# A change to a kernel

A Trainium2 kernel in raw Bass. Each change is traced through the code before it is run; then its result is given, and at the end why.

## The reference

~~~python
import numpy as np
import jax
import jax.numpy as jnp
def _softmax(x, axis=-1):
    return jax.nn.softmax(x, axis=axis)
def _gelu(x):
    return jax.nn.gelu(x, approximate=True)
def _silu(x):
    return jax.nn.silu(x)
def _sigmoid(x):
    return jax.nn.sigmoid(x)
def _layernorm(x, axis=-1, eps=1e-5):
    m = jnp.mean(x, axis=axis, keepdims=True)
    v = jnp.var(x, axis=axis, keepdims=True)
    return (x - m) / jnp.sqrt(v + eps)
def _scatter_add(tgt, idx, src, axis=0):
    return tgt.at[idx].add(src)
def _segment_sum(src, seg, n):
    return jax.ops.segment_sum(src, seg, n)
kernel_name = 'mk_adj_resnorm_d1_adj_256_fcae62'
def setup_inputs(seed: int = 0):
    np.random.seed(seed)
    _w = jnp.asarray
    def _rec_inputs():
        import jax
        import jax.numpy as jnp
        _gk = jax.random.key(seed)
        x = -0.0002928 + 1 * jax.random.normal(jax.random.fold_in(_gk, 1), (8, 2048, 256), jnp.float32)
        _a = jax.random.bernoulli(jax.random.fold_in(_gk, 2), 0.015625, (8, 2048, 2048))
        _a = jnp.logical_or(_a, jnp.swapaxes(_a, -1, -2))
        _a = jnp.logical_or(_a, jnp.eye(2048, dtype=bool))
        adj = _a.astype(jnp.int32)
        return x, adj
    x, adj = _rec_inputs()
    def _L0_gnn_setup():
        import jax, jax.numpy as jnp
        import numpy as np
        ALPHA = 0.2
        NEG_INF = -9000000000000000.0
        key = jax.random.key(seed)
        k1, k2, k3, k4 = jax.random.split(key, 4)
        B, N, D = (8, 2048, 256)
        h = jax.random.normal(k1, (B, N, D), dtype=jnp.float32)
        adj = jax.random.randint(k2, (B, N, N), 0, 2, dtype=jnp.int32)
        W = jax.random.normal(k3, (D, D), dtype=jnp.float32) * (1.0 / np.sqrt(D))
        a = jax.random.normal(k4, (2 * D, 1), dtype=jnp.float32) * 0.05
        return {'h': h, 'adj': adj, 'W': W, 'a': a}
    _L0_gnn_all = _L0_gnn_setup()
    _L0_gnn_in = {k: v for k, v in _L0_gnn_all.items() if k in ('W', 'a', )}
    del _L0_gnn_all
    return {
        "x": x,
        "adj": adj,
        "L0_gnn_W": _L0_gnn_in["W"],
        "L0_gnn_a": _L0_gnn_in["a"],
    }
def reference(x, adj, L0_gnn_W, L0_gnn_a):
    import jax
    import jax.numpy as jnp
    def _L0_gnn_ref(h, adj, W, a):
        import jax, jax.numpy as jnp
        import numpy as np
        ALPHA = 0.2
        NEG_INF = -9000000000000000.0
        Wh = jnp.einsum('bnd,od->bno', h, W)
        D = Wh.shape[-1]
        a1, a2 = (a[:D, 0], a[D:, 0])
        s1 = Wh @ a1
        s2 = Wh @ a2
        e = jax.nn.leaky_relu(s1[:, :, None] + s2[:, None, :], negative_slope=ALPHA)
        e = jnp.where(adj > 0, e, NEG_INF)
        attention = jax.nn.softmax(e, axis=-1)
        h_prime = jnp.einsum('bij,bjd->bid', attention, Wh)
        return h_prime
    x = _layernorm(x + _L0_gnn_ref(x, adj, L0_gnn_W, L0_gnn_a), axis=-1)
    return x
_drawn_inputs = setup_inputs
def setup_inputs(seed=0):
    import zlib
    import numpy as np
    out = dict(_drawn_inputs(seed))
    spreads = {}
    factors = {}
    for name, (base, spread) in spreads.items():
        noise = np.random.default_rng([zlib.crc32(name.encode()), seed]).standard_normal(out[name].shape)
        drawn = base * np.exp(spread * noise) if base else spread * noise
        out[name] = jnp.asarray(drawn.astype(out[name].dtype))
    for name, factor in factors.items():
        out[name] = (out[name] * factor).astype(out[name].dtype)
    return out
~~~

## The kernel

This version passes the check below. Parts that the changes do not touch are left out, as marked.

~~~python
import math
from contextlib import ExitStack
import concourse.bass as bass
from concourse import mybir
P = 128
ALPHA = 0.2
NEG_INF = -9.0e15
LN_EPS = 1e-5
SCORE_BOUND = 6.0
VAR_MIN, VAR_MAX = 1e-3, 256.0
XW_SCALE = 64.0
WH_SCALE = XW_SCALE * XW_SCALE
# ... lines 13 to 28 left out
QE, CE, DE = range(3)
NX = 3
# ... lines 31 to 39 left out
def gat_kernel(nc, x, adj, W, a, out):
    B, N, D = x.shape
    KB = D // P
    NT = N // P
    R = 4
    GR = R * P
    GN = N // GR
    TQ = 4
    QC = TQ * P
    DV = D + 1
    NM = NX + D
    NG = NM + 2
    STEPS = B * NT
    GROUPS = B * GN
# ... lines 54 to 57 left out
    s1_dram = nc.dram_tensor("s1_rows", [GROUPS, GR], F32, kind="Internal").ap()
    with ExitStack() as ctx:
        def sb(name, shape, dt=F32):
            return ctx.enter_context(nc.sbuf_tensor(name, shape, dt))
        def psum(name, shape, dt=F32):
            return ctx.enter_context(nc.psum_tensor(name, shape, dt))
        def sem(name):
            return ctx.enter_context(nc.semaphore(name))
        ident = sb("ident", [P, P])
# ... lines 67 to 70 left out
        adj_q = sb("adj_q", [P, TQ, R, QC], I32)
        mask = sb("mask", [P, N])
        w = sb("w", [P, 2, NT, GR])
        s1r = sb("s1r", [P, 2, GR])
        xg = sb("xg", [P, 2, R, D])
        xr = sb("xr", [P, 2, R, D])
        wt_hl = sb("wt_hl", [P, 2, KB, NM], F16)
        xT = sb("xT", [P, 2, 2, KB, P], F16)
        yb = sb("yb", [P, 2, R, D])
        dj = sb("dj", [P, 2])
        qc = sb("qc", [P, STEPS, 2])
        words = sb("words", [P, STEPS, 2])
        down = sb("down", [P, 4, 2])
# ... lines 84 to 90 left out
        nb = sb("nb", [P, 2])
        code = sb("code", [P, 2, 2 * P], I32)
        bits = sb("bits", [P, 4], I32)
        consts = sb("consts", [P, 6])
        ok = sb("ok", [P, 2, R])
        all_ok = sb("all_ok", [P, 4])
        in_range = sb("in_range", [P, 2, STEPS, 2])
        verdict = sb("verdict", [P, 1], I32)
        ones = sb("ones", [P, P])
        g_st = sb("g_st", [P, 16])
        spare = sb("spare", [P, 4])
# ... lines 102 to 108 stand in the diff
        ident_ok = sem("ident_ok")
        wt_ps = sem("wt_ps")
        wt_ok = sem("wt_ok")
        consts_ok = sem("consts_ok")
        adj_in = [sem(f"adj_in{i}") for i in range(TQ)]
        x_in = [sem(f"x_in{i}") for i in range(2)]
        x_first = [sem(f"x_first{i}") for i in range(2)]
        xr_in = [sem(f"xr_in{i}") for i in range(2)]
        row_ps = sem("row_ps")
        s1_out = [sem(f"s1_out{i}") for i in range(2)]
        s1_in = [sem(f"s1_in{i}") for i in range(2)]
        stored = [sem(f"stored{i}") for i in range(2)]
        mask_ok = sem("mask_ok")
        folded = sem("folded")
        code_ok = sem("code_ok")
        codeT_ps = sem("codeT_ps")
        edges_ok = sem("edges_ok")
        w_ok = sem("w_ok")
        xT_ps = sem("xT_ps")
        xT_hi_ok = sem("xT_hi_ok")
        xT_ok = sem("xT_ok")
        wt_hi_ok = sem("wt_hi_ok")
        wt_lo_ok = sem("wt_lo_ok")
        wh_ps = sem("wh_ps")
        ext_ok = sem("ext_ok")
        dj_ok = sem("dj_ok")
        hi_ok = sem("hi_ok")
        lo_ok = sem("lo_ok")
        acc_ps = sem("acc_ps")
        words_ok = sem("words_ok")
        y_ok = sem("y_ok")
# ... lines 140 to 169 left out
        hi_chain = sem("hi_chain")
        U0, A0, B0 = 2, 1, 1
        g_x = xg[:, 0, 0]
        g_xT = s1r[:, 0, 0:KB * P].rearrange("p (k n) -> p k n", k=KB)
        g_wh = v[:].rearrange("p b t k d -> p (b t k d)").bitcast(F32)[:, 0:NT * NG].rearrange("p (t d) -> p t d", t=NT)
        g_adj = adj_q[:, 0].rearrange("p r j -> p (r j)")
        g_s2, g_m, g_e = [adj_q[:, i].rearrange("p r j -> p (r j)").bitcast(F32) for i in (1, 2, 3)]
        g_pT = w[:, 0].rearrange("p t q -> p (t q)")[:, 0:N].rearrange("p (t q) -> p t q", t=NT)
        g_xr, g_y, g_sq, g_out = xr[:, 0, 0], yb[:, 0, 0], yb[:, 0, 1], yb[:, 1, 0]
        g_ps_t = acc + [ps_c, ps_e]
        g_s2_dram = s1_dram.rearrange("(b g) c -> b (g c)", b=B)
        word_half = words[:].bitcast(F16).rearrange("p s (k h) -> p s k h", h=2)
        w_half = w[:].bitcast(F16).rearrange("p g t (i h) -> p g t h i", h=2)
        LOW, HIGH = 0, 1
        bytes_of = mask[:].bitcast(U8)
# ... lines 185 to 187 left out
        edge_bytes = ps_e[:].bitcast(U8)
        HI, LO = 0, 1
        block = ctx.enter_context(nc.Block())
        class At:
            def __init__(self, b, gp, gpar, c, par):
# ... lines 193 to 219 stand in the diff
            with nc.allow_non_contiguous_dma("512 words once"):
                sp.dma_start(a_sb[:], a.rearrange("(h c p) one -> p h (c one)", h=2, p=P)).then_inc(w_in, 16)
            def known(*values):
                for value in values:
                    if not isinstance(value, int):
                        sp.compute_val(value)
            def x_rows(X):
                return xf[bass.ds(X * GR, GR), :].rearrange("(c p) d -> p c d", p=P)
            def load_quad(X, c, masks):
                src = adjf[bass.ds(X * GR, GR), c * QC:(c + 1) * QC].rearrange("(p r) j -> p r j", r=R)
# ... lines 230 to 232 left out
            sp.dma_start(xg[:, 0], x_rows(0)).then_inc(x_in[0], 16)
            sp.dma_start(xg[:, 1], x_rows(1)).then_inc(x_in[1], 16)
            for i in range(2):
                sp.dma_start(xr[:, i], x_rows(2 + i)).then_inc(x_first[i], 16)
            for c in range(4):
                load_quad(0, c, 0)
            sp.wait_ge(xT_ps, 4)
            sp.dma_start(xg[:, 0], x_rows(4)).then_inc(x_in[0], 16)
            for c in range(3):
# ... lines 242 to 272 stand in the diff
                        k = b * NT + t
                        rows = xf[bass.ds(k * P, P), :]
                        known(k + 1, rows.offset * 4)
                        sp.wait_ge(g_xT_ps, k + 1)
                        sp.dma_start(g_x, rows).then_inc(g_x_in, 16)
                    row = g_s2_dram[bass.ds(b, 1), :]
                    known((b + 1) * NT + 1, row.offset * 4)
                    sp.wait_ge(g_wh_ok, (b + 1) * NT + 1)
# ... lines 281 to 285 left out
                    with sp.Fori(0, NT) as t:
                        k = b * NT + t
                        rows, arows, orows = xf[bass.ds(k * P, P), :], adjf[bass.ds(k * P, P), :], outf[bass.ds(k * P, P), :]
# ... lines 289 to 295 left out
                sp.wait_ge(g_stored, B * NT * 16 + 16)
            sp.wait_ge(verdict_ok, 1)
# ... lines 298 to 300 left out
        def _(pool):
            nc.gpsimd.memset(ident[:], 0.0).then_inc(ident_zero, 1)
            pool.wait_ge(ident_zero, 1)
            nc.gpsimd.affine_select(out=ident[:], in_=ident[:], compare_op=ALU.not_equal, fill=1.0, base=0,
# ... lines 305 to 324 stand in the diff
                    wait(pool, o_ok, s - 1)
                    wait(pool, pool_chain, s * K + 1)
                    nc.gpsimd.tensor_tensor(rs[:, i:i + 1], ve[:, i:i + 1], consts[:, 1:2], ALU.pow).then_inc(pool_chain, 1)
                    wait(pool, pool_chain, s * K + 2)
# ... lines 329 to 335 stand in the diff
            pe.wait_ge(w_in, 32)
            for kb in range(KB):
                for ob in range(KB):
                    mm = pe.transpose(acc[0][:, kb * D + ob * P:kb * D + (ob + 1) * P],
                                      w_sb[:, ob, kb * P:(kb + 1) * P], ident[:])
            mm.then_inc(acc_ps, A0)
            for kb in range(KB):
                for ob in range(KB):
                    mm = pe.matmul(acc[1][:, 2 * kb:2 * kb + 2], w_sb[:, ob, kb * P:(kb + 1) * P],
# ... lines 345 to 354 stand in the diff
                for i in range(2):
# ... lines 356 to 408 stand in the diff
                with pe.Fori(0, B) as b:
                    with pe.Fori(0, NT) as t:
# ... lines 411 to 417 stand in the diff
                        for kb in range(KB):
                            mm = pe.matmul(ps_w[0][:, 0:NG], g_xT[:, kb, :], wt[:, kb, :],
                                           start=(kb == 0), stop=(kb == KB - 1))
                        mm.then_inc(g_wh_ps, 1)
                    with pe.Fori(0, NT) as t:
                        k = b * NT + t
                        pe.wait_ge(g_p_ok, k + 1)
                        for j in range(NT):
                            mm = pe.transpose(g_ps_t[j // TQ][:, j % TQ * P:(j % TQ + 1) * P],
                                              g_e[:, j * P:(j + 1) * P], ident[:])
                        mm.then_inc(g_pT_ps, 1)
# ... lines 429 to 435 stand in the diff
            with pe.If(pe.value_load(verdict[0:1, 0:1], min_val=0, max_val=1) != 0):
                general()
        @block.scalar
        def _(act):
            act.wait_ge(consts_ok, 13)
            nc.scalar.activation(spare[:, 0:1], consts[:, 0:1], ACT.Exp)
            act.wait_ge(wt_ps, 1)
            nc.scalar.activation(wt[:, :, NX:NM], acc[0][:, 0:KB * D].rearrange("p (k o) -> p k o", k=KB), ACT.Copy)
            sc12 = acc[1][:, 0:2 * KB].rearrange("p (k o) -> p k o", k=KB)
# ... lines 445 to 456 stand in the diff
                group = at.G if last >= 0 else at.G - 1
                k = at.s - back + 1
                wait(act, rs_ok, k)
                nc.scalar.activation(yb[:, slot, c], yb[:, slot, c], ACT.Identity,
                                     bias=nb[:, c % 2:c % 2 + 1], scale=rs[:, c % 2:c % 2 + 1]).then_inc(o_ok, 1)
                if c == 3:
# ... lines 463 to 510 stand in the diff
            def general():
                with act.Fori(0, B * NT) as k:
                    act.wait_ge(g_e_ok, k + 1)
                    nc.scalar.activation(g_e, g_e, ACT.Exp, bias=g_st[:, 1:2],
                                         accum_out=g_st[:, 2:3]).then_inc(g_p_ok, 1)
                    act.wait_ge(g_var_ok, k + 1)
                    nc.scalar.activation(g_st[:, 12:13], g_st[:, 11:12], ACT.Sqrt).then_inc(g_std_ok, 1)
# ... lines 518 to 521 left out
        def _(dve):
# ... lines 523 to 526 left out
            nc.vector.memset(consts[:, 4:5], LOG_Q).then_inc(consts_ok, 1)
            nc.vector.memset(down[:], ROUND_DOWN).then_inc(consts_ok, 1)
            nc.vector.memset(consts[:, 5:6], -0.5).then_inc(consts_ok, 1)
            nc.vector.memset(bits[:, 0:1].bitcast(U8), 1).then_inc(consts_ok, 1)
            for k in range(1, 4):
                nc.vector.memset(bits[:, k:k + 1], k).then_inc(consts_ok, 1)
            for i in range(2):
                nc.vector.memset(ps_w[i][:, NM:NM + 1], WH_SCALE).then_inc(consts_ok, 1)
            nc.vector.memset(ok[:], 1.0).then_inc(stored[0], 16)
# ... lines 536 to 560 stand in the diff
                    i = self.i
                    wait(dve, acc_ps, self.k + A0)
                    self.rd = link(nc.vector.reciprocal(rd[:, i:i + 1], acc[i][:, D:DV]))
                def residual(self):
                    i, at = self.i, self.at
                    if self.c == 0:
                        wait(dve, xr_in[self.slot], 32 * at.b + 16 * at.gp + 16)
                        wait(dve, stored[self.slot], 32 * at.b + 16 * at.gp + 16)
# ... lines 569 to 588 left out
            def first_mask(slot):
                dve.wait_ge(adj_in[slot], 16)
                nc.vector.tensor_scalar(
                    bytes_of[:, slot * QC * R:(slot + 1) * QC * R].rearrange("p (j r) -> p r j", r=R),
                    adj_q[:, slot], 0, 1.0, ALU.is_gt, ALU.mult).then_inc(mask_ok, 1)
            def fold(pair, half):
                wait(dve, mask_ok, pair * 2 + 2)
                nc.vector.scalar_tensor_tensor(out=quarters[:, half, 0::2], in0=quarters[:, half, 1::2],
                                               scalar=bits[:, 1:2], in1=quarters[:, half, 0::2],
                                               op0=ALU.logical_shift_left, op1=ALU.bitwise_or).then_inc(folded, 1)
            def pack(pair, half):
                wait(dve, folded, pair + 1)
                wait(dve, codeT_ps, pair - 1)
                nc.vector.scalar_tensor_tensor(out=code[:, half], in0=quarters[:, half, 2],
                                               scalar=bits[:, 2:3], in1=quarters[:, half, 0],
                                               op0=ALU.logical_shift_left, op1=ALU.bitwise_or).then_inc(code_ok, 1)
            def unpack(c, pair, m):
                wait(dve, codeT_ps, pair + 1)
                wait(dve, w_ok, m)
                for i in range(2):
                    k = c % 2 * 2 + i
                    if k == 0:
                        last = nc.vector.tensor_scalar(edge_words[:, i], codeT[:, c // 2], bits[:, 0:1], None,
                                                       ALU.bitwise_and)
                    else:
                        last = nc.vector.tensor_scalar(edge_words[:, i], codeT[:, c // 2], bits[:, k:k + 1], bits[:, 0:1],
                                                       ALU.logical_shift_right, ALU.bitwise_and)
                last.then_inc(edges_ok, 1)
            def neighbours(c, first):
                wait(dve, words_ok, first + c + 1)
                return link(nc.vector.tensor_scalar(cq[:, c % 2], words[:, bass.ds((first + c) * TQ, TQ), 1],
                                                    1.0, None, ALU.mult))
            def weights(c, m, slot, quad):
                wait(dve, edges_ok, m + 1)
                wait(dve, dve_chain, quad)
                for j in range(TQ):
                    last = nc.vector.scalar_tensor_tensor(out=w[:, slot, c * TQ + j], in0=s1r[:, slot],
                                                          scalar=cq[:, c % 2, j:j + 1],
# ... lines 627 to 655 stand in the diff
                        rows.variance()
# ... lines 657 to 679 stand in the diff
            rows.moments()
            rows.variance()
            rows.check()
            flat = [in_range[:, i].rearrange("p s c -> p (s c)") for i in range(2)]
            nc.vector.memset(ones[:], 1.0).then_inc(ok_all_chain, 1)
            nc.vector.tensor_scalar(in_range[:, 0], qc[:], Q_MAX, None, ALU.is_lt).then_inc(ok_all_chain, 1)
            dve.wait_ge(ok_all_chain, 2)
            nc.vector.scalar_tensor_tensor(out=in_range[:, 1], in0=qc[:], scalar=Q_MIN, in1=in_range[:, 0],
                                           op0=ALU.is_gt, op1=ALU.mult).then_inc(ok_all_chain, 1)
# ... lines 689 to 695 left out
            nc.vector.tensor_scalar(verdict[:], ps_w[0][:, 0:1], P - 0.5, None, ALU.is_lt).then_inc(verdict_ok, 1)
            def general():
                CH = 11
                for i in range(2):
                    dve.wait_ge(stored[i], GROUPS // 2 * 16 + 16)
                for i, free in enumerate((g_xT_ps, g_wh_ok, g_mask_ok, g_res_ok)):
                    nc.vector.memset(g_st[:, i:i + 1], 0.0).then_inc(free, 1)
                nc.vector.memset(g_st[:, 4:5], 0.0).then_inc(g_stored, 16)
                with dve.Fori(0, B) as b:
# ... lines 705 to 711 stand in the diff
                          .then_inc(g_wh_ok, 1)
                    with dve.Fori(0, NT) as t:
                        k = b * NT + t
                        n = [0]
# ... lines 716 to 731 left out
                        nc.vector.tensor_scalar(g_st[:, 1:2], g_st[:, 0:1], -1.0, None, ALU.mult).then_inc(g_e_ok, 1)
                        dve.wait_ge(g_pT_ps, k + 1)
                        for j in range(NT // TQ):
                            cp = nc.vector.tensor_copy(g_pT[:, j * TQ:(j + 1) * TQ].rearrange("p t q -> p (t q)"),
                                                       g_ps_t[j][:])
                        cp.then_inc(g_pT_ok, 1)
                        dve.wait_ge(g_p_ok, k + 1)
# ... lines 739 to 745 stand in the diff
                        link(nc.vector.tensor_scalar(g_st[:, 10:11], g_st[:, 4:5], 1.0 / D, None, ALU.mult))
                        link(nc.vector.tensor_scalar(g_y, g_y, g_st[:, 10:11], None, ALU.subtract))
                        link(nc.vector.scalar_tensor_tensor(out=g_sq, in0=g_y, scalar=1.0 / D, in1=g_y,
                                                            op0=ALU.mult, op1=ALU.mult, accum_out=g_st[:, 5:6]))
                        nc.vector.tensor_scalar(g_st[:, 11:12], g_st[:, 5:6], LN_EPS, None, ALU.add).then_inc(g_var_ok, 1)
# ... lines 751 to 753 left out
                        nc.vector.tensor_scalar(g_out, g_y, g_st[:, 13:14], None, ALU.mult).then_inc(g_y_ok, 1)
# ... lines 755 to 774 left out
~~~

## The check

Each version is built for the chip and then run in the instruction-level simulator with its race detector on. The run must end, and the outputs must be finite and agree with the reference within bounds. A version can fail by a data race, a semaphore race, a deadlock, NaN or inf, wrong values, a read of memory that it has not written, or a refusal by the build. The simulator fills memory that was never written with NaN and refuses most reads of bytes that still belong to an earlier tile.

## Change 1, to the kernel above

~~~diff
--- before.py
+++ after.py
@@ -102,7 +102,7 @@
         ps_c = psum("ps_c", [P, 512])
         ps_e = psum("ps_e", [P, 512])
         acc = [psum(f"acc{i}", [P, 512]) for i in range(2)]
-        ps_x = psum("ps_x", [P, 512])
+        ps_x = [psum(f"ps_x{i}", [P, 512]) for i in range(2)]
         ps_w = [psum(f"ps_w{i}", [P, 512]) for i in range(2)]
         w_in = sem("w_in")
         ident_zero = sem("ident_zero")
@@ -193,27 +193,19 @@
                 self.b, self.gp, self.gpar, self.c, self.par = b, gp, gpar, c, par
                 self.G = b * GN + gp * 2 + gpar
                 self.s = self.G * 4 + c
-                last = isinstance(b, int) and isinstance(gp, int)
-                G = self.G if last else 0
-                self.main = not (last and self.G < 0)
-                self.after_first = not last or self.s > 0
-                self.proj = not last or G + 4 < GROUPS
-                self.xpose = not last or self.s + 17 < STEPS
-                self.s1_out = not last or -3 <= G < GROUPS - 3
-                self.split = not last or 0 <= G < GROUPS - 1
-                self.row = last and self.s == -11
-                self.first_masks = {-12: 1, -11: 2, -7: 3, -4: 4}.get(self.s) if last else None
-                self.first_fold = {-10: 0, -4: 1}.get(self.s) if last else None
-                self.first_pair = {-9: 0, -3: 1}.get(self.s) if last else None
-                self.first_quad = {-9: 0, -6: 1, -3: 2, -1: 3}.get(self.s) if last else None
-                self.fold = c % 2 == 1 and (not last or TQ <= self.s + 5 < STEPS)
-                self.mask = not last or TQ <= self.s + 7 < STEPS
+                self.after_first = self.s > 0
+                self.proj = self.G + 4 < GROUPS
+                self.xpose = self.s + 17 < STEPS
+                self.s1_out = self.G < GROUPS - 3
+                self.split = self.G < GROUPS - 1
+                self.fold = c % 2 == 1 and self.s + 5 < STEPS
+                self.mask = self.s + 7 < STEPS
         def wait(eng, s, value):
             if not isinstance(value, int) or value > 0:
                 eng.wait_ge(s, value)
-        def run(eng, group):
-            for g in range((B + 1) * GN):
-                group(g // GN - 1, g % GN // 2, g % 2, (g // GN + 1) % 2)
+        def run(group):
+            for g in range(GROUPS):
+                group(g // GN, g % GN // 2, g % 2, g // GN % 2)
         @block.sync
         def _(sp):
             sp.dma_start(w_sb[:], W.rearrange("(c p) k -> p c k", p=P)).then_inc(w_in, 16)
@@ -242,31 +234,25 @@
                 load_quad(1, c, c + 1)
             def group(b, gp, gpar, par):
                 G = b * GN + gp * 2 + gpar
-                static = isinstance(G, int)
-                if not static or -1 <= G < GROUPS - 2:
+                if -1 <= G < GROUPS - 2:
                     src = s1_dram[bass.ds(G + 2, 1), :].broadcast_to([P, GR])
-                    known(src.offset * 4, 32 * b + 16 * gp + 32, G * 4 + 4)
                     wait(sp, s1_out[gpar], 32 * b + 16 * gp + 32)
                     wait(sp, w_ok, G * 4 + 4)
                     sp.dma_start(s1r[:, gpar], src).then_inc(s1_in[gpar], 16)
-                if not static or 0 <= G <= GROUPS - 5:
-                    src = x_rows(min(G + 5, GROUPS - 1) if static else G + 5)
-                    known(G * 4 + 16, src.offset * 4)
+                if 0 <= G < GROUPS - 5:
                     wait(sp, xT_ps, G * 4 + 16)
-                    sp.dma_start(xg[:, (gpar + 1) % 2], src).then_inc(x_in[(gpar + 1) % 2], 16)
+                    sp.dma_start(xg[:, (gpar + 1) % 2], x_rows(G + 5)).then_inc(x_in[(gpar + 1) % 2], 16)
                 for c in range(4):
                     X, slot = (G + 2, 3) if c == 0 else (G + 3, c - 1)
-                    if not static or G >= -1 and X < GROUPS:
+                    if X < GROUPS:
                         load_quad(X, slot, G * 4 + c + 8)
-                    if c == 1 and (not static or -1 <= G < GROUPS - 1):
-                        src = x_rows(G + 1)
-                        known(src.offset * 4, G * 4 + B0)
+                    if c == 1 and G < GROUPS - 1:
                         wait(sp, bn_ok, G * 4 + B0)
-                        if static and G < 1:
+                        if G < 1:
                             sp.wait_ge(xT_ps, G * 4 + 16)
-                        sp.dma_start(xr[:, (gpar + 1) % 2], src).then_inc(xr_in[(gpar + 1) % 2], 16)
-            for g in range((B + 1) * GN):
-                group(g // GN - 1, g % GN // 2, g % 2, (g // GN + 1) % 2)
+                        sp.dma_start(xr[:, (gpar + 1) % 2], x_rows(G + 1)).then_inc(xr_in[(gpar + 1) % 2], 16)
+            group(-1, 1, 1, 1)
+            run(group)
             def general():
                 with sp.Fori(0, B) as b:
                     with sp.Fori(0, NT) as t:
@@ -305,20 +291,20 @@
                                     pattern=[[-1, P]], channel_multiplier=1).then_inc(ident_ok, 1)
             pool.wait_ge(consts_ok, 13)
             K = 3
+            def four_words(X):
+                wait(pool, ext_ok, X * 4 + 4)
+                four = qc[:, bass.ds(X * 4, 4), :]
+                nc.gpsimd.tensor_tensor(word_half[:, bass.ds(X * 4, 4), :, HIGH], four,
+                                        down[:], ALU.mult).then_inc(hi_chain, 1)
+                wait(pool, hi_chain, X + 1)
+                nc.gpsimd.tensor_tensor(word_half[:, bass.ds(X * 4, 4), :, LOW], four,
+                                        word_half[:, bass.ds(X * 4, 4), :, HIGH],
+                                        ALU.subtract).then_inc(words_ok, 1)
             def group(b, gp, gpar, par):
                 for c in range(4):
                     at = At(b, gp, gpar, c, par)
                     if c == 2 and at.proj:
-                        wait(pool, ext_ok, at.G * 4 + 20)
-                        four = qc[:, bass.ds(at.G * 4 + 16, 4), :]
-                        nc.gpsimd.tensor_tensor(word_half[:, bass.ds(at.G * 4 + 16, 4), :, HIGH], four,
-                                                down[:], ALU.mult).then_inc(hi_chain, 1)
-                        wait(pool, hi_chain, at.G + 5)
-                        nc.gpsimd.tensor_tensor(word_half[:, bass.ds(at.G * 4 + 16, 4), :, LOW], four,
-                                                word_half[:, bass.ds(at.G * 4 + 16, 4), :, HIGH],
-                                                ALU.subtract).then_inc(words_ok, 1)
-                    if not at.main:
-                        continue
+                        four_words(at.G + 4)
                     i, s = c % 2, at.s
                     wait(pool, bn_ok, s + 1 + B0)
                     nc.gpsimd.tensor_tensor(ve[:, i:i + 1], mv[:, gpar, c, 1:2], consts[:, 0:1], ALU.add).then_inc(pool_chain, 1)
@@ -329,7 +315,9 @@
                     nc.gpsimd.tensor_tensor(nm[:, i:i + 1], mv[:, gpar, c, 0:1], rs[:, i:i + 1], ALU.mult).then_inc(pool_chain, 1)
                     wait(pool, pool_chain, s * K + 3)
                     nc.gpsimd.tensor_tensor(nb[:, i:i + 1], consts[:, 2:3], nm[:, i:i + 1], ALU.subtract).then_inc(rs_ok, 1)
-            run(pool, group)
+            for X in range(GN):
+                four_words(X)
+            run(group)
         @block.tensor
         def _(pe):
             pe.wait_ge(ident_ok, 1)
@@ -345,10 +333,23 @@
                                    a_sb[:, :, ob], start=(ob == 0), stop=(ob == KB - 1))
             mm.then_inc(wt_ps, 1)
             PARTS = ((0, 0), (1, 0), (0, 1))
-            def x_tile(u, rows=xg):
+            def x_tile(n, u, rows):
                 for kb in range(KB):
-                    mm = pe.transpose(ps_x[:, kb * P:(kb + 1) * P], rows[:, u // 4, u % 4, kb * P:(kb + 1) * P], ident[:])
+                    mm = pe.transpose(ps_x[n % 2][:, kb * P:(kb + 1) * P], rows[:, u // 4, u % 4, kb * P:(kb + 1) * P], ident[:])
                 mm.then_inc(xT_ps, 1)
+            def project(i):
+                for kb in range(KB):
+                    for xp, wp in PARTS:
+                        mm = pe.matmul(ps_w[i][:, 0:NM], xT[:, i, xp, kb, :], wt_hl[:, wp, kb, :],
+                                       start=(kb == 0 and xp + wp == 0), stop=(kb == KB - 1 and wp == 1))
+                mm.then_inc(wh_ps, 1)
+            def aggregate(c, gpar, par, tiles):
+                for t in tiles:
+                    out, rows = acc[c % 2][:, 0:DV], slice(c * P, (c + 1) * P)
+                    pe.matmul(out, w_half[:, gpar, t, HIGH, rows], v[:, par, t, HI, 0:DV], start=(t == 0), stop=False)
+                    pe.matmul(out, w_half[:, gpar, t, HIGH, rows], v[:, par, t, LO, 0:DV], start=False, stop=False)
+                    mm = pe.matmul(out, w_half[:, gpar, t, LOW, rows], v[:, par, t, HI, 0:DV], start=False, stop=(t == NT - 1))
+                return mm
             def code_pair(pair, half, unpacked):
                 wait(pe, code_ok, pair + 1)
                 wait(pe, edges_ok, unpacked)
@@ -356,53 +357,54 @@
                     mm = pe.transpose(ps_c[:, (half * 2 + i) * P:(half * 2 + i + 1) * P],
                                       code[:, half, i * P:(i + 1) * P].bitcast(F32), ident[:])
                 mm.then_inc(codeT_ps, 1)
-            pe.wait_ge(x_in[0], 16)
-            x_tile(0)
-            pe.wait_ge(wt_lo_ok, 1)
+            def first_batch():
+                pe.wait_ge(x_in[0], 16)
+                x_tile(0, 0, xg)
+                x_tile(1, 1, xg)
+                pe.wait_ge(wt_lo_ok, 1)
+                for n in range(NT):
+                    pe.wait_ge(xT_ok, n + 1)
+                    u = n + 2
+                    if u <= NT:
+                        if u % 4 == 0:
+                            wait(pe, *((x_in[1], 16), (x_first[0], 16), (x_first[1], 16), (x_in[0], 32))[u // 4 - 1])
+                        x_tile(u, u % 8, xr if 8 <= u < NT else xg)
+                    wait(pe, lo_ok, n - 1)
+                    project(n % 2)
+                    if n == 5:
+                        pe.wait_ge(words_ok, 1)
+                        for i in range(TQ):
+                            mm = pe.transpose(acc[0][:, i * P:(i + 1) * P], words[:, i, 0:1].broadcast_to([P, P]), ident[:])
+                        mm.then_inc(row_ps, 1)
+                        code_pair(0, 0, 0)
+                    if n == 10:
+                        code_pair(1, 1, 2)
+            first_batch()
             def group(b, gp, gpar, par):
                 for c in range(4):
                     at = At(b, gp, gpar, c, par)
                     s, G, n, m = at.s, at.G, at.s + 16, at.s + 4
-                    if at.split and c % 2 == 0:
-                        code_pair(at.G * 2 + 2 + c // 2, c // 2, m)
+                    if at.split and c % 2 == 0 and s > 0:
+                        code_pair(G * 2 + 2 + c // 2, c // 2, m)
                     if at.xpose or at.proj:
-                        wait(pe, xT_ok, n + 1)
+                        pe.wait_ge(xT_ok, n + 1)
                     if at.xpose:
-                        first = isinstance(n, int) and 2 * TQ <= n + 1 < NT
-                        if c == 3 and isinstance(n, int) and n + 1 < NT:
-                            wait(pe, x_first[n // 4 - 1] if first else x_in[1], 16)
-                        elif c == 3:
-                            wait(pe, x_in[(gpar + 1) % 2], 32 * at.b + 16 * at.gp + 16 * ((gpar + 5) // 2))
-                        x_tile((gpar * 4 + c + 1) % 8, xr if first else xg)
+                        if c == 3:
+                            wait(pe, x_in[(gpar + 1) % 2], 32 * b + 16 * gp + 16 * ((gpar + 5) // 2))
+                        x_tile(n + 1, (gpar * 4 + c + 1) % 8, xg)
                     if at.proj:
-                        wait(pe, lo_ok, n - 1)
-                        for kb in range(KB):
-                            for xp, wp in PARTS:
-                                mm = pe.matmul(ps_w[c % 2][:, 0:NM], xT[:, c % 2, xp, kb, :], wt_hl[:, wp, kb, :],
-                                               start=(kb == 0 and xp + wp == 0), stop=(kb == KB - 1 and wp == 1))
-                        mm.then_inc(wh_ps, 1)
-                    if at.row:
-                        pe.wait_ge(words_ok, 1)
-                        for i in range(TQ):
-                            mm = pe.transpose(acc[0][:, i * P:(i + 1) * P], words[:, i, 0:1].broadcast_to([P, P]), ident[:])
-                        mm.then_inc(row_ps, 1)
-                    if at.first_pair is not None:
-                        code_pair(at.first_pair, at.first_pair, at.first_pair * 2)
-                    if at.main:
-                        wait(pe, y_ok, s - 1 + U0)
-                        out = acc[c % 2][:, 0:DV]
-                        for t in range(NT):
-                            if c == 0 and t % TQ == 0:
-                                wait(pe, w_ok, G * 4 + t // TQ + 1)
-                                wait(pe, lo_ok, at.b * NT + t + TQ)
-                            mm = pe.matmul(out, w_half[:, gpar, t, HIGH, c * P:(c + 1) * P], v[:, par, t, HI, 0:DV],
-                                           start=(t == 0), stop=False)
-                            mm = pe.matmul(out, w_half[:, gpar, t, HIGH, c * P:(c + 1) * P], v[:, par, t, LO, 0:DV],
-                                           start=False, stop=False)
-                            mm = pe.matmul(out, w_half[:, gpar, t, LOW, c * P:(c + 1) * P], v[:, par, t, HI, 0:DV],
-                                           start=False, stop=(t == NT - 1))
-                        mm.then_inc(acc_ps, 1)
-            run(pe, group)
+                        pe.wait_ge(lo_ok, n - 1)
+                        project(c % 2)
+                    wait(pe, y_ok, s - 1 + U0)
+                    for q in range(4):
+                        if s == 0 and q == 3:
+                            code_pair(2, 0, 4)
+                        if c == 0:
+                            pe.wait_ge(w_ok, G * 4 + q + 1)
+                            pe.wait_ge(lo_ok, b * NT + q * TQ + TQ)
+                        mm = aggregate(c, gpar, par, range(q * TQ, q * TQ + TQ))
+                    mm.then_inc(acc_ps, 1)
+            run(group)
             pe.wait_ge(ok_all, 1)
             pe.matmul(ps_w[0][:, 0:1], ones[:], all_ok[:, 2:3], start=True, stop=True).then_inc(ok_ps, 1)
             def general():
@@ -411,7 +413,7 @@
                         k = b * NT + t
                         pe.wait_ge(g_x_in, (k + 1) * 16)
                         for kb in range(KB):
-                            mm = pe.transpose(ps_x[:, kb * P:(kb + 1) * P], g_x[:, kb * P:(kb + 1) * P], ident[:])
+                            mm = pe.transpose(ps_x[0][:, kb * P:(kb + 1) * P], g_x[:, kb * P:(kb + 1) * P], ident[:])
                         mm.then_inc(g_xT_ps, 1)
                         pe.wait_ge(g_xT_ok, k + 1)
                         pe.wait_ge(g_wh_ok, k + 1)
@@ -429,7 +431,7 @@
                         pe.wait_ge(g_pT_ok, k + 1)
                         pe.wait_ge(g_res_ok, k + 1)
                         for j in range(NT):
-                            mm = pe.matmul(ps_x[:, 0:D], g_pT[:, j, :], g_wh[:, j, NX:NM],
+                            mm = pe.matmul(ps_x[0][:, 0:D], g_pT[:, j, :], g_wh[:, j, NX:NM],
                                            start=(j == 0), stop=(j == NT - 1))
                         mm.then_inc(g_o_ps, 1)
             pe.wait_ge(verdict_ok, 1)
@@ -445,12 +447,39 @@
             for col, h, f in ((QE, 0, ALPHA - 1), (CE, 1, 1 - ALPHA), (DE, 1, ALPHA), (NM + S2, 1, 1.0), (NM + S1, 0, 1.0)):
                 last = nc.scalar.activation(wt[:, :, col:col + 1], sc12[:, :, h:h + 1], ACT.Copy, scale=f)
             last.then_inc(wt_ok, 1)
-            act.wait_ge(xT_ps, 1)
-            nc.scalar.activation(xT[:, 0, 0], ps_x[:, 0:KB * P].rearrange("p (k o) -> p k o", k=KB), ACT.Copy,
-                                 scale=XW_SCALE)\
-              .then_inc(xT_hi_ok, 1)
+            def x_high(n):
+                act.wait_ge(xT_ps, n + 1)
+                wait(act, wh_ps, n - 1)
+                nc.scalar.activation(xT[:, n % 2, 0], ps_x[n % 2][:, 0:KB * P].rearrange("p (k o) -> p k o", k=KB),
+                                     ACT.Copy, scale=XW_SCALE).then_inc(xT_hi_ok, 1)
+            def values(n):
+                i, bank = n % 2, ps_w[n % 2]
+                act.wait_ge(wh_ps, n + 1)
+                wait(act, lo_ok, n - 1)
+                nc.scalar.activation(dj[:, i:i + 1], bank[:, DE:DE + 1], ACT.Exp,
+                                     scale=1 / WH_SCALE, bias=consts[:, 3:4]).then_inc(dj_ok, 1)
+                nc.scalar.activation(qc[:, n], bank[:, QE:CE + 1],
+                                     ACT.Exp, scale=1 / WH_SCALE, bias=consts[:, 4:5]).then_inc(ext_ok, 1)
+                act.wait_ge(dj_ok, n + 1)
+                nc.scalar.activation(v[:, n // NT % 2, n % NT, HI, 0:DV], bank[:, NX:NX + DV], ACT.Identity,
+                                     scale=dj[:, i:i + 1]).then_inc(hi_ok, 1)
+            def store_row(X):
+                act.wait_ge(words_ok, X + 1)
+                with nc.allow_non_contiguous_dma("512 words"):
+                    act.dma_start(s1_dram[bass.ds(X, 1), :].rearrange("o (c p) -> p (o c)", p=P),
+                                  words[:, bass.ds(X * 4, 4), 0]).then_inc(s1_out[X % 2], 16)
+            def mask_quad(q):
+                slot = q % TQ
+                act.wait_ge(adj_in[slot], (q // TQ + 1) * 16)
+                wait(act, code_ok, (q - TQ) // 2 + 1)
+                act.wait_ge(mask_ok, q)
+                nc.scalar.activation(
+                    bytes_of[:, slot * QC * R:(slot + 1) * QC * R].rearrange("p (j r) -> p r j", r=R),
+                    adj_q[:, slot], ACT.Sign, bias=consts[:, 5:6]).then_inc(mask_ok, 1)
+            x_high(0)
             act.wait_ge(wt_ok, 1)
             nc.scalar.activation(wt_hl[:, 0], wt[:, :, 0:NM], ACT.Copy, scale=XW_SCALE).then_inc(wt_hi_ok, 1)
+            x_high(1)
             def normalise(at, back=1):
                 last = at.c - back
                 slot, c = (at.gpar, last) if last >= 0 else (1 - at.gpar, 3)
@@ -463,48 +492,35 @@
                     wait(act, o_ok, k)
                     act.dma_start(outf[bass.ds(group * GR, GR), :].rearrange("(c p) d -> p c d", p=P),
                                   yb[:, slot]).then_inc(stored[slot], 16)
+            def first_batch():
+                for n in range(NT):
+                    if n + 2 <= NT:
+                        x_high(n + 2)
+                    values(n)
+                    if n == 5:
+                        act.wait_ge(row_ps, 1)
+                        nc.scalar.activation(s1r[:, 0], acc[0][:], ACT.Copy).then_inc(s1_in[0], 16)
+                    if n in (8, 12):
+                        store_row(n // 4 - 1)
+                    if n in (5, 8, 12, 14, 15):
+                        mask_quad((5, 8, 12, 14, 15).index(n) + 2)
+            first_batch()
             def group(b, gp, gpar, par):
                 for c in range(4):
                     at = At(b, gp, gpar, c, par)
-                    s, n, i = at.s, at.s + 16, c % 2
-                    t = at.gp * 8 + gpar * 4 + c
-                    bank = ps_w[i]
+                    s, n = at.s, at.s + 16
                     if at.xpose:
-                        wait(act, xT_ps, n + 2)
-                        wait(act, wh_ps, n)
-                        nc.scalar.activation(xT[:, 1 - i, 0], ps_x[:, 0:KB * P].rearrange("p (k o) -> p k o", k=KB),
-                                             ACT.Copy, scale=XW_SCALE).then_inc(xT_hi_ok, 1)
+                        x_high(n + 1)
                     if c == 1 and at.s1_out:
-                        wait(act, words_ok, at.G + 4)
-                        wait(act, s1_in[1 - gpar], 32 * at.b + 16 * at.gp + 16 * ((gpar + 1) // 2) + 16)
-                        with nc.allow_non_contiguous_dma("512 words"):
-                            act.dma_start(s1_dram[bass.ds(at.G + 3, 1), :].rearrange("o (c p) -> p (o c)", p=P),
-                                          words[:, bass.ds(at.G * 4 + 12, 4), 0]).then_inc(s1_out[1 - gpar], 16)
-                    if at.row:
-                        act.wait_ge(row_ps, 1)
-                        nc.scalar.activation(s1r[:, 0], acc[0][:], ACT.Copy).then_inc(s1_in[0], 16)
+                        wait(act, s1_in[1 - gpar], 32 * b + 16 * gp + 16 * ((gpar + 1) // 2) + 16)
+                        store_row(at.G + 3)
                     if at.proj:
-                        wait(act, wh_ps, n + 1)
-                        wait(act, lo_ok, n - 1)
-                        nc.scalar.activation(dj[:, i:i + 1], bank[:, DE:DE + 1], ACT.Exp,
-                                             scale=1 / WH_SCALE, bias=consts[:, 3:4]).then_inc(dj_ok, 1)
-                        nc.scalar.activation(qc[:, bass.ds(n, 1), :].rearrange("p o d -> p (o d)"), bank[:, QE:CE + 1],
-                                             ACT.Exp, scale=1 / WH_SCALE, bias=consts[:, 4:5]).then_inc(ext_ok, 1)
-                        wait(act, dj_ok, n + 1)
-                        vt = v[:, 1 - par, bass.ds(t, 1), :, :].rearrange("p o k d -> p (o k) d")
-                        nc.scalar.activation(vt[:, HI, 0:DV], bank[:, NX:NX + DV], ACT.Identity,
-                                             scale=dj[:, i:i + 1]).then_inc(hi_ok, 1)
+                        values(n)
                     if at.mask:
-                        slot = (c + 3) % TQ
-                        wait(act, adj_in[slot], (at.G + (c + 7) // TQ + 1) * 16)
-                        wait(act, code_ok, at.G * 2 + (c + 3) // 2 + 1)
-                        wait(act, mask_ok, s + 7)
-                        nc.scalar.activation(
-                            bytes_of[:, slot * QC * R:(slot + 1) * QC * R].rearrange("p (j r) -> p r j", r=R),
-                            adj_q[:, slot], ACT.Sign, bias=consts[:, 5:6]).then_inc(mask_ok, 1)
-                    if at.main and at.after_first:
+                        mask_quad(s + 7)
+                    if at.after_first:
                         normalise(at)
-            run(act, group)
+            run(group)
             normalise(At(B - 1, 1, 1, 3, 1), back=0)
             for i in range(2):
                 act.wait_ge(stored[i], GROUPS // 2 * 16 + 16)
@@ -536,25 +552,32 @@
             nc.vector.memset(mv[:], 1.0).then_inc(bn_ok, B0)
             nc.vector.memset(spare[:, 1:2], 0.0).then_inc(stored[1], 16)
             nc.vector.memset(spare[:, 2:3], 0.0).then_inc(y_ok, U0)
+            nc.vector.memset(spare[:, 0:1], 0.0).then_inc(s1_out[0], 16)
             chain = Count()
             def link(ins):
                 ins.then_inc(dve_chain, 1)
                 return chain.add()
-            def x_low(i, k):
-                wait(dve, xT_hi_ok, k + 1)
-                nc.vector.scalar_tensor_tensor(out=xT[:, i, 1],
-                                               in0=ps_x[:, 0:KB * P].rearrange("p (k o) -> p k o", k=KB),
-                                               scalar=XW_SCALE, in1=xT[:, i, 0],
+            def x_low(n):
+                dve.wait_ge(xT_hi_ok, n + 1)
+                nc.vector.scalar_tensor_tensor(out=xT[:, n % 2, 1],
+                                               in0=ps_x[n % 2][:, 0:KB * P].rearrange("p (k o) -> p k o", k=KB),
+                                               scalar=XW_SCALE, in1=xT[:, n % 2, 0],
                                                op0=ALU.mult, op1=ALU.subtract).then_inc(xT_ok, 1)
-            dve.wait_ge(consts_ok, 13)
-            x_low(0, 0)
+            def value_low(n):
+                i, vt = n % 2, v[:, n // NT % 2, n % NT]
+                dve.wait_ge(hi_ok, n + 1)
+                nc.vector.scalar_tensor_tensor(out=vt[:, LO, 0:DV], in0=ps_w[i][:, NX:NX + DV],
+                                               scalar=dj[:, i:i + 1], in1=vt[:, HI, 0:DV],
+                                               op0=ALU.mult, op1=ALU.subtract).then_inc(lo_ok, 1)
+            x_low(0)
             dve.wait_ge(wt_hi_ok, 1)
             nc.vector.scalar_tensor_tensor(out=wt_hl[:, 1], in0=wt[:, :, 0:NM], scalar=XW_SCALE, in1=wt_hl[:, 0],
                                            op0=ALU.mult, op1=ALU.subtract).then_inc(wt_lo_ok, 1)
+            x_low(1)
             class Finish:
                 def __init__(self, at, back=1):
                     last = at.c - back
-                    self.on = at.after_first and at.main
+                    self.on = at.after_first
                     self.slot, self.c = (at.gpar, last) if last >= 0 else (1 - at.gpar, 3)
                     self.at, self.k, self.i = at, at.s - back + 1, self.c % 2
                 def divisor(self):
@@ -627,29 +650,49 @@
                                                           in1=edge_bytes[:, j * GR:(j + 1) * GR],
                                                           op0=ALU.max, op1=ALU.mult)
                 last.then_inc(w_ok, 1)
+            def first_quad(q):
+                quad = neighbours(q, 0)
+                unpack(q, q // 2, q)
+                dve.wait_ge(s1_in[0], 16)
+                weights(q, q, 0, quad)
+            def first_batch():
+                for n in range(NT):
+                    if n + 2 <= NT:
+                        x_low(n + 2)
+                    value_low(n)
+                    if n == 2:
+                        first_mask(0)
+                    if n == 4:
+                        first_mask(1)
+                        fold(0, 0)
+                        pack(0, 0)
+                    if n == 9:
+                        fold(1, 1)
+                        pack(1, 1)
+                    if n == 15:
+                        fold(2, 0)
+                        pack(2, 0)
+                    if n in (5, 8, 12, 15):
+                        first_quad((5, 8, 12, 15).index(n))
+            first_batch()
             def group(b, gp, gpar, par):
-                static = isinstance(b, int) and isinstance(gp, int)
-                G = b * GN + gp * 2 + gpar
                 for c in range(4):
                     at = At(b, gp, gpar, c, par)
-                    s, n, m, i = at.s, at.s + 16, at.s + 4, c % 2
-                    t = at.gp * 8 + gpar * 4 + c
+                    s, n, m = at.s, at.s + 16, at.s + 4
                     rows = Finish(at)
-                    if at.first_masks:
-                        first_mask(at.first_masks - 1)
+                    pair = at.G * 2 + (c + 5) // 2
                     if rows.on:
                         rows.divisor()
                     if at.fold:
-                        fold(at.G * 2 + (c + 5) // 2, (c + 5) // 2 % 2)
+                        fold(pair, pair % 2)
                     if at.xpose:
-                        x_low(1 - i, n + 1)
+                        x_low(n + 1)
                     if at.fold:
-                        pack(at.G * 2 + (c + 5) // 2, (c + 5) // 2 % 2)
+                        pack(pair, pair % 2)
                     if rows.on:
                         rows.residual()
                     if at.split:
-                        first = (at.b + (at.gp if gpar else 0)) * GN if not static else (at.G + 1) // GN * GN
-                        quad = neighbours(c, first)
+                        quad = neighbours(c, (at.G + 1) // GN * GN)
                         unpack(c, at.G * 2 + 2 + c // 2, m)
                     if rows.on:
                         rows.moments()
@@ -657,23 +700,11 @@
                         rows.check()
                     if at.split:
                         if c == 0:
-                            wait(dve, s1_in[1 - gpar], 32 * at.b + 16 * at.gp + 16 * ((gpar + 1) // 2) + 16)
+                            wait(dve, s1_in[1 - gpar], 32 * b + 16 * gp + 16 * ((gpar + 1) // 2) + 16)
                         weights(c, m, 1 - gpar, quad)
                     if at.proj:
-                        vt = v[:, 1 - par, bass.ds(t, 1), :, :].rearrange("p o k d -> p (o k) d")
-                        wait(dve, hi_ok, n + 1)
-                        nc.vector.scalar_tensor_tensor(out=vt[:, LO, 0:DV], in0=ps_w[i][:, NX:NX + DV],
-                                                       scalar=dj[:, i:i + 1], in1=vt[:, HI, 0:DV],
-                                                       op0=ALU.mult, op1=ALU.subtract).then_inc(lo_ok, 1)
-                    if at.first_fold is not None:
-                        fold(at.first_fold, at.first_fold)
-                        pack(at.first_fold, at.first_fold)
-                    if at.first_quad is not None:
-                        quad = neighbours(at.first_quad, 0)
-                        unpack(at.first_quad, at.first_quad // 2, at.first_quad)
-                        wait(dve, s1_in[0], 16)
-                        weights(at.first_quad, at.first_quad, 0, quad)
-            run(dve, group)
+                        value_low(n)
+            run(group)
             rows = Finish(At(B - 1, 1, 1, 3, 1), back=0)
             rows.divisor()
             rows.residual()
@@ -705,7 +736,7 @@
                     with dve.Fori(0, NT) as t:
                         k = b * NT + t
                         dve.wait_ge(g_xT_ps, k + 2)
-                        nc.vector.tensor_copy(g_xT, ps_x[:, 0:KB * P].rearrange("p (k o) -> p k o", k=KB))\
+                        nc.vector.tensor_copy(g_xT, ps_x[0][:, 0:KB * P].rearrange("p (k o) -> p k o", k=KB))\
                           .then_inc(g_xT_ok, 1)
                         dve.wait_ge(g_wh_ps, k + 1)
                         nc.vector.tensor_copy(g_wh[:, bass.ds(t, 1), :].rearrange("p o d -> p (o d)"), ps_w[0][:, 0:NG])\
@@ -739,7 +770,7 @@
                         link(nc.vector.reciprocal(g_st[:, 3:4], g_st[:, 2:3]))
                         dve.wait_ge(g_o_ps, k + 1)
                         dve.wait_ge(g_xr_in, (k + 1) * 16)
-                        nc.vector.scalar_tensor_tensor(out=g_y, in0=ps_x[:, 0:D], scalar=g_st[:, 3:4], in1=g_xr,
+                        nc.vector.scalar_tensor_tensor(out=g_y, in0=ps_x[0][:, 0:D], scalar=g_st[:, 3:4], in1=g_xr,
                                                        op0=ALU.mult, op1=ALU.add, accum_out=g_st[:, 4:5])\
                           .then_inc(g_res_ok, 1)
                         dve.wait_ge(g_res_ok, k + 2)
~~~

### Trace

**Step 1. Hunks in order.**
- `ps_x` becomes two banks.
- `At` drops its negative-group fields. `run` covers `GROUPS` groups instead of `(B + 1) * GN`.
- SP: `known` calls go, the lead-in becomes one `group(-1, 1, 1, 1)`, and the dummy last `xg` load goes.
- Pool: `four_words(X)` is factored out, with X = 0..3 before the groups.
- PE: `x_tile(n, u, rows)` alternates banks, `project`, `aggregate` and `first_batch` appear, and the pair 2 transpose moves inside the first aggregation.
- PE general path: `ps_x[0]`.
- ACT: `x_high`, `values`, `store_row`, `mask_quad`, `first_batch`. Row 0 is no longer stored.
- DVE prologue: `memset(spare[:, 0:1], 0.0).then_inc(s1_out[0], 16)` is added, `dve.wait_ge(consts_ok, 13)` is removed, and `x_low` runs for 0 and 1.
- DVE: `value_low`, `first_quad`, `first_batch`. General path uses `ps_x[0]`.

**Step 2. PSUM space.** The banks are `ps_c`, `ps_e`, `acc` x2, `ps_x` x2 and `ps_w` x2, eight in all, each [P, 512] fp32 or 2 KiB. The Trainium skill's PSUM page gives eight banks of 2 KiB per partition, so the sum is exactly 16384 bytes and fits.

**Step 3. The two transpose banks.** With N = 2048 and GR = 512: NT = 16, GN = 4, GROUPS = 32, STEPS = 128. Does `x_tile(u)` overwrite a bank still being read?
- At n = 0, PE waits `xT_ok` 1, then writes tile 2 into `ps_x[0]`. That count comes from `x_low(0)`, which itself waited for `x_high(0)`, so both readers are done.
- At n = 6, tile 8 waits `xT_ok` 7, which covers tile 6, and `x_first[0]`.
- At n = 14, tile 16 waits `xT_ok` 15 and `x_in[0]` 32.
- For reuse of `xT`, `x_high(n)` waits `wh_ps` n - 1, so project n - 2 has finished.
- `project(n)` waits `lo_ok` n - 1, so the `ps_w` readers of n - 2 are done.

Every reuse is covered.

**Step 4. First-batch progress.** Could the four engines wait in a cycle?
- Pool word 0 needs `ext_ok` 4, given by `values(3)`. PE asks for `words_ok` 1 at n = 5, after `project(5)`.
- DVE packs pair 0 at n = 4 from `mask_ok` 2. PE transposes it at n = 5.
- ACT copies the row at n = 5, `s1_in[0]` reaches 16, and DVE runs `first_quad(0)`.
- ACT masks quads 2 and 3 at n = 5 and 8, so `mask_ok` is 4 and DVE folds pair 1 at n = 9.
- PE's pair 1 at n = 10 needs `edges_ok` 2, given by quads 0 and 1 at n = 5 and 8.
- Quads 4, 5 and 6 ask for `code_ok` 1, 1 and 2. The last comes from n = 9. Pair 2 at n = 15 needs `mask_ok` 6, reached at ACT n = 14.

No cycle appears. At s = 0, PE aggregates quarters 0 to 2 on `w_ok` 1, 2 and 3, then `code_pair(2, 0, 4)` waits `edges_ok` 4 from `first_quad(3)`. DVE's unpack of pair 2 waits `codeT_ps` 3, already supplied without needing DVE's later `value_low(16)`.

**Step 5. SP lead-in.** `group(-1,1,1,1)` waits `s1_out[1]` at -32 + 16 + 32 = 16, given by `store_row(1)` at ACT n = 8. Its `xr[:, 0]` load waits `xT_ps` 12, after tiles 8..11 used that slot. At G = 0 the `xr[:, 1]` load waits 16, after tiles 12..15. The last `xg` load is G = 26, group 31, and transposes stop at tile 127.

**Step 6. `s1_out[0]` without row 0.** G = 0 waits for 32: 16 from the memset and 16 from `store_row(2)`. Could row 4's store fill it? That store waits `s1_in[0]` 32, which comes from the load behind this very wait. Row 0 is copied from `acc[0]` into `s1r[:, 0]`, and its DRAM row is not loaded by the main path. The counts agree.

**Step 7. Removed `dve.wait_ge(consts_ok, 13)`.** Are DVE's own `bits` and `consts` memsets ordered before its later reads? `x_low(0)` waits `xT_hi_ok` 1, from ACT's `x_high(0)`. ACT began with `act.wait_ge(consts_ok, 13)`. The order is carried through ACT, and `fold` and `unpack` come later still.

**Step 8. The bytes of the added memset.** Who else touches `spare[:, 0:1]`? ACT does, in its first instructions:

`act.wait_ge(consts_ok, 13)`
`nc.scalar.activation(spare[:, 0:1], consts[:, 0:1], ACT.Exp)`

DVE now also writes it:

`nc.vector.memset(spare[:, 0:1], 0.0).then_inc(s1_out[0], 16)`

The two older seeds take columns 1:2 and 2:3, disjoint from the Exp output. The new one takes the same four bytes in every partition.

**Step 9. Does anything order the pair?** The printed DVE increments of `consts_ok` number nine: `LOG_Q`, `down`, -0.5, `bits[:, 0:1]`, three more `bits` and two `ps_w`. The four left-out lines 523 to 526 fit the other four of 13. Whatever they hold, the printed memsets after the `ps_w` pair increment `stored`, `bn_ok`, `y_ok` and `s1_out`, not `consts_ok`. ACT's wait therefore covers only instructions before the new memset.

In the other direction, the Exp carries no `then_inc`, and the hunk shows no DVE wait on ACT before the memset; the first printed one after it is in `x_low(0)`. ACT's later wait on DVE cannot help, since the Exp was issued earlier. After the thirteenth increment, DVE proceeds to `ok`, `mv` and the `spare` columns while ACT is free to run the Exp. The architecture page of the Trainium skill says engines run in parallel and synchronize only through semaphores. These are two unordered writes to one SBUF address. The value looks unused, but the conflict stands.

**Step 10. Remaining places.** `values(n)` writes `v[:, n // NT % 2, n % NT]`. For n = 32 it waits `wh_ps` 33, and PE issues that project after aggregation of s = 15, the last reader of half 0. Matmuls complete in order by the TensorE page, so the reuse is safe. `mask_quad(s + 7)` at s = 0 waits `adj_in[3]` 32 and `code_ok` 2, matching the old expressions. Row stores in the main loop keep their `s1_in` waits.

**Step 11. Weighing.** The pipeline rewrite traces without deadlock, wrong slot or bank reuse. The new seed memset and ACT's warm-up Exp both write `spare[:, 0:1]` with no semaphore path either way. That holds on every schedule and comes at the very start, ahead of any output. The main doubt is whether the detector reports two writes whose result is unused. The forecast is a data race reported on `spare`.

Verdict before the run: it fails with a data race (chance of passing: 9 in 100).

### Result

The version failed with a data race.

~~~text
RaceCondition: Single-core race (core 0)
WRITE(spare) without proper synchronization with prior op WRITE(spare) which is Activation instruction #1, but this WRITE is only synchronized with Activation instructions through #0.
Prior Instruction I-10100 : ACT Activation wait:S[consts_ok]>=13 out=[dt.float32@spare_set:[[4, 128], [1, 1]]] in=[dt.float32@consts_set:[[6, 128], [1, 1]], 0, 1, 0] func=ActivationFunctionType.Exp 
Current Instruction I-12220 : DVE Memset out=[dt.float32@spare_set:[[4, 128], [1, 1]]] mode=Const constant=0  update:S[s1_out0]+=16
~~~

## Trying a fix

Steps 8 and 9 found this fault. The current WRITE is DVE I-12220, whose update is `s1_out0` += 16; the prior one is ACT I-10100, the Exp behind `consts_ok` >= 13. Both name `spare_set` at [[4, 128], [1, 1]]. The seed needs bytes of its own, and printed lines leave column 3 unused.

~~~diff
--- before.py
+++ after.py
@@ -553,5 +553,5 @@
             nc.vector.memset(spare[:, 1:2], 0.0).then_inc(stored[1], 16)
             nc.vector.memset(spare[:, 2:3], 0.0).then_inc(y_ok, U0)
-            nc.vector.memset(spare[:, 0:1], 0.0).then_inc(s1_out[0], 16)
+            nc.vector.memset(spare[:, 3:4], 0.0).then_inc(s1_out[0], 16)
             chain = Count()
             def link(ins):
~~~

`spare` is [P, 4]; the Exp keeps column 0, the older seeds columns 1 and 2, and the new seed takes column 3. No printed line names that column, so the write conflict goes. The increment of 16 is kept, so the wait for 32 at G = 0 still counts the seed and `store_row(2)`. No space is added. The risks are a left-out line that uses column 3 and a later fault of the large rewrite that the early stop hid; both look small. Chance of passing: 88 in 100.

The patched version passed the check.

The run confirms that with the seed in column 3 the check passes; the patched version was not run on a chip. The patch cures the fault: the two writes no longer share bytes, and no wait is added. It gives up nothing of the change and takes the last column of `spare` that no printed line names. The forecast left open whether a left-out line uses it. ACT's Exp output could have been moved there instead.

## Why change 1 failed

The deciding rule is that two engines' writes to the same bytes need an order between them. The message applies it, and the Trainium skill's architecture page gives its ground: engines synchronize only through semaphores. The kernel before the change had the same Exp, but its DVE seeds took columns 1:2 and 2:3 only, so nothing met it.

On a chip (not run) either order would leave a value in column 0 that no printed line reads, and the semaphore counts do not depend on it. By the printed code only the checker objects; left-out lines could hold a reader.

The trace in hindsight. The forecast was right. Step 8 found the shared column and step 9 decided it. The recount holds: nine printed `consts_ok` increments, `s1_out[1]` at 16 for group -1, 32 on `s1_out[0]` at G = 0, and `mask_ok` 6 for pair 2. Step 9 leaned on left-out lines 523 to 526 for the other four increments, but its conclusion did not need them. The result settles the doubt in step 11 whether two writes with an unused result are reported. The pass of the patched version supports, in the simulator, the closings of steps 2 to 7 and 10.

To carry over. When a dummy memset is added only to seed a semaphore, check every read or write of the scratch bytes it takes by its own engine, another engine or a DMA, throwaway outputs such as a table warm-up included. Each needs an order with the memset by semaphores, directly or through other engines, or on the memset's own engine by a wait or an explicit drain; otherwise the memset needs bytes of its own.
